# Layer 3 row buffers: fixed views of resident tiles for the gathered adjacency rows, the pool slots for the rounded copies, and the staging buffers of the final product

A Trainium2 kernel in Tile, reviewed for correctness before it was run.

## The reference

~~~python
import numpy as np
import jax
import jax.numpy as jnp
def _softmax(x, axis=-1):
    return jax.nn.softmax(x, axis=axis)
def _gelu(x):
    return jax.nn.gelu(x, approximate=True)
def _silu(x):
    return jax.nn.silu(x)
def _sigmoid(x):
    return jax.nn.sigmoid(x)
def _layernorm(x, axis=-1, eps=1e-5):
    m = jnp.mean(x, axis=axis, keepdims=True)
    v = jnp.var(x, axis=axis, keepdims=True)
    return (x - m) / jnp.sqrt(v + eps)
def _scatter_add(tgt, idx, src, axis=0):
    return tgt.at[idx].add(src)
def _segment_sum(src, seg, n):
    return jax.ops.segment_sum(src, seg, n)
kernel_name = 'mk_adj_preln_d4_adj_128_7f21da'
def setup_inputs(seed: int = 0):
    np.random.seed(seed)
    _w = jnp.asarray
    def _rec_inputs():
        import jax
        import jax.numpy as jnp
        _gk = jax.random.key(seed)
        x = -9.29e-05 + 0.1 * jax.random.normal(jax.random.fold_in(_gk, 1), (2708, 128), jnp.float32)
        _w = (1.0 + jnp.arange(2708, dtype=jnp.float32)) ** -0.5
        _w = _w / _w.mean()
        _pij = jnp.clip(0.0014771 * _w[:, None] * _w[None, :], 0.0, 1.0)
        _a = jax.random.uniform(jax.random.fold_in(_gk, 2), (2708, 2708)) < _pij
        _a = jnp.logical_or(_a, jnp.eye(2708, dtype=bool))
        _af = _a.astype(jnp.float32)
        adj = _af
        return x, adj
    x, adj = _rec_inputs()
    def _L0_gnn_setup():
        import jax, jax.numpy as jnp
        import numpy as np
        N = 8192
        IN_DIM = 128
        OUT_DIM = 128
        DENSITY = 0.01
        key = jax.random.key(seed)
        kx, ka, kw, ks, kd = jax.random.split(key, 5)
        x = jax.random.normal(kx, (N, IN_DIM), dtype=jnp.float32) * 0.1
        adj_matrix = (jax.random.uniform(ka, (N, N)) < DENSITY).astype(jnp.float32)
        adj_matrix = jnp.maximum(adj_matrix, jnp.eye(N, dtype=jnp.float32))
        weight = jax.random.normal(kw, (OUT_DIM, IN_DIM), dtype=jnp.float32) * 0.05
        att_src = jax.random.normal(ks, (1, OUT_DIM), dtype=jnp.float32) * 0.1
        att_dst = jax.random.normal(kd, (1, OUT_DIM), dtype=jnp.float32) * 0.1
        return {'x': x, 'adj_matrix': adj_matrix, 'weight': weight, 'att_src': att_src, 'att_dst': att_dst}
    _L0_gnn_all = _L0_gnn_setup()
    _L0_gnn_in = {k: v for k, v in _L0_gnn_all.items() if k in ('weight', 'att_src', 'att_dst', )}
    del _L0_gnn_all
    def _L1_gnn_setup():
        import jax, jax.numpy as jnp
        import numpy as np
        N = 8192
        F = 128
        key = jax.random.key(seed)
        k1, k2, k3 = jax.random.split(key, 3)
        x = jax.random.normal(k1, (N, F), dtype=jnp.float32)
        adj = jax.random.uniform(k2, (N, N), dtype=jnp.float32)
        limit = float(np.sqrt(6.0 / (F + F)))
        weight = jax.random.uniform(k3, (F, F), dtype=jnp.float32, minval=-limit, maxval=limit)
        return {'x': x, 'adj': adj, 'weight': weight}
    _L1_gnn_all = _L1_gnn_setup()
    _L1_gnn_in = {k: v for k, v in _L1_gnn_all.items() if k in ('weight', )}
    del _L1_gnn_all
    def _L2_gnn_setup():
        import jax, jax.numpy as jnp
        import numpy as np
        N, C_IN, C_OUT = (8192, 128, 128)
        BN_EPS = 1e-05
        EDGE_PROB = 0.004
        key = jax.random.key(seed)
        k1, k2, k3, k4, k5, k6 = jax.random.split(key, 6)
        node_features = jax.random.normal(k1, (N, C_IN), dtype=jnp.float32)
        adjacency_matrix = (jax.random.uniform(k2, (N, N)) < EDGE_PROB).astype(jnp.float32)
        s = 1.0 / np.sqrt(C_IN)
        W_n = jax.random.uniform(k3, (C_OUT, C_IN), jnp.float32, -s, s)
        b_n = jax.random.uniform(k4, (C_OUT,), jnp.float32, -s, s)
        W_c = jax.random.uniform(k5, (C_OUT, C_IN), jnp.float32, -s, s)
        b_c = jax.random.uniform(k6, (C_OUT,), jnp.float32, -s, s)
        gamma = jnp.ones((C_OUT,), jnp.float32)
        beta = jnp.zeros((C_OUT,), jnp.float32)
        return {'node_features': node_features, 'adjacency_matrix': adjacency_matrix, 'W_n': W_n, 'b_n': b_n, 'W_c': W_c, 'b_c': b_c, 'gamma': gamma, 'beta': beta}
    _L2_gnn_all = _L2_gnn_setup()
    _L2_gnn_in = {k: v for k, v in _L2_gnn_all.items() if k in ('W_n', 'b_n', 'W_c', 'b_c', 'gamma', 'beta', )}
    del _L2_gnn_all
    def _L3_gnn_setup():
        import jax, jax.numpy as jnp
        import numpy as np
        N_NODE = 4096
        N_FEA_IN = 128
        N_FEA_OUT = 128
        key = jax.random.key(seed)
        k_x, k_a, k_w, k_att = jax.random.split(key, 4)
        stdv_w = 1.0 / np.sqrt(N_FEA_OUT)
        stdv_a = 1.0 / np.sqrt(2 * N_FEA_OUT)
        X = jax.random.normal(k_x, (N_NODE, N_FEA_IN), dtype=jnp.float32)
        A = jax.random.uniform(k_a, (N_NODE, N_NODE), dtype=jnp.float32)
        W = jax.random.uniform(k_w, (N_FEA_IN, N_FEA_OUT), minval=-stdv_w, maxval=stdv_w, dtype=jnp.float32)
        a = jax.random.uniform(k_att, (1, 2 * N_FEA_OUT), minval=-stdv_a, maxval=stdv_a, dtype=jnp.float32)
        return {'X': X, 'A': A, 'W': W, 'a': a}
    _L3_gnn_all = _L3_gnn_setup()
    _L3_gnn_in = {k: v for k, v in _L3_gnn_all.items() if k in ('W', 'a', )}
    del _L3_gnn_all
    return {
        "x": x,
        "adj": adj,
        "L0_gnn_weight": _L0_gnn_in["weight"],
        "L0_gnn_att_src": _L0_gnn_in["att_src"],
        "L0_gnn_att_dst": _L0_gnn_in["att_dst"],
        "L1_gnn_weight": _L1_gnn_in["weight"],
        "L2_gnn_W_n": _L2_gnn_in["W_n"],
        "L2_gnn_b_n": _L2_gnn_in["b_n"],
        "L2_gnn_W_c": _L2_gnn_in["W_c"],
        "L2_gnn_b_c": _L2_gnn_in["b_c"],
        "L2_gnn_gamma": _L2_gnn_in["gamma"],
        "L2_gnn_beta": _L2_gnn_in["beta"],
        "L3_gnn_W": _L3_gnn_in["W"],
        "L3_gnn_a": _L3_gnn_in["a"],
    }
def reference(x, adj, L0_gnn_weight, L0_gnn_att_src, L0_gnn_att_dst, L1_gnn_weight, L2_gnn_W_n, L2_gnn_b_n, L2_gnn_W_c, L2_gnn_b_c, L2_gnn_gamma, L2_gnn_beta, L3_gnn_W, L3_gnn_a):
    import jax
    import jax.numpy as jnp
    def _L0_gnn_ref(x, adj_matrix, weight, att_src, att_dst):
        import jax, jax.numpy as jnp
        import numpy as np
        N = 8192
        IN_DIM = 128
        OUT_DIM = 128
        DENSITY = 0.01
        H = x @ weight.T
        alpha_src = jnp.sum(H * att_src[0], axis=-1)
        alpha_dst = jnp.sum(H * att_dst[0], axis=-1)
        C = alpha_src[None, :] + alpha_dst[:, None]
        Tau = adj_matrix.T * jnp.exp(jnp.maximum(0.2 * C, C))
        att_weights = Tau / jnp.sum(Tau, axis=1, keepdims=True)
        Z = adj_matrix.T * att_weights @ H
        return Z
    def _L1_gnn_ref(x, adj, weight):
        import jax, jax.numpy as jnp
        import numpy as np
        N = 8192
        F = 128
        n = adj.shape[0]
        adj_hat = adj + jnp.eye(n, dtype=adj.dtype)
        deg = jnp.sum(adj_hat, axis=1)
        d_inv_sqrt = (deg + 1e-08) ** (-0.5)
        support = d_inv_sqrt[:, None] * adj_hat * d_inv_sqrt[None, :]
        out = jnp.matmul(jnp.matmul(support, x), weight)
        return jax.nn.relu(out)
    def _L2_gnn_ref(node_features, adjacency_matrix, W_n, b_n, W_c, b_c, gamma, beta):
        import jax, jax.numpy as jnp
        import numpy as np
        N, C_IN, C_OUT = (8192, 128, 128)
        BN_EPS = 1e-05
        EDGE_PROB = 0.004
        deg = adjacency_matrix.sum(axis=1, keepdims=True)
        deg = jnp.where(deg == 0, jnp.ones_like(deg), deg)
        agg = adjacency_matrix.T @ node_features / deg
        h = agg @ W_n.T + b_n + node_features @ W_c.T + b_c
        mu = h.mean(axis=0)
        var = ((h - mu) ** 2).mean(axis=0)
        h_norm = (h - mu) * jax.lax.rsqrt(var + BN_EPS)
        return jax.nn.relu(gamma * h_norm + beta)
    def _L3_gnn_ref(X, A, W, a):
        import jax, jax.numpy as jnp
        import numpy as np
        N_NODE = 4096
        N_FEA_IN = 128
        N_FEA_OUT = 128
        XW = jnp.matmul(X, W)
        f = W.shape[1]
        s_col = jnp.matmul(XW, a[0, :f])
        s_row = jnp.matmul(XW, a[0, f:])
        Z1 = jax.nn.leaky_relu(s_row[:, None] + s_col[None, :], negative_slope=0.01)
        den = jnp.exp(Z1)
        num = jnp.matmul(A, den)
        att = jnp.where(num != 0, den / jnp.where(num != 0, num, 1.0), 0.0)
        H = jnp.matmul(A, jnp.matmul(att, XW))
        return H
    h = jnp.maximum(_layernorm(x, axis=-1), 0.0)
    x = x + _L0_gnn_ref(h, adj, L0_gnn_weight, L0_gnn_att_src, L0_gnn_att_dst)
    h = jnp.maximum(_layernorm(x, axis=-1), 0.0)
    x = x + _L1_gnn_ref(h, adj, L1_gnn_weight)
    h = jnp.maximum(_layernorm(x, axis=-1), 0.0)
    x = x + _L2_gnn_ref(h, adj, L2_gnn_W_n, L2_gnn_b_n, L2_gnn_W_c, L2_gnn_b_c, L2_gnn_gamma, L2_gnn_beta)
    h = jnp.maximum(_layernorm(x, axis=-1), 0.0)
    x = x + _L3_gnn_ref(h, adj, L3_gnn_W, L3_gnn_a)
    return x
~~~

## The kernel before

This version deadlocked:

~~~text
DeadlockException: Deadlock detected!
Tile rows_2979 (needed by I-2982, InstDMACopy from kernel.py::403) is waiting for a slot of tag 'rows' (without tag= or offset=, a tile's tag is its name) of pool 'steps' (bufs=4); all of that tag's slots are held by rows_2847, rows_2854, rows_2861, rows_2868.
Tile hs_4445 (needed by I-4446, InstDMACopy from kernel.py::58) is waiting for a slot of tag 'hs' (without tag= or offset=, a tile's tag is its name) of pool 'big' (bufs=1); all of that tag's slots are held by hs_4373.
Tile hT_4453 (needed by I-4454, InstDMACopy from kernel.py::58) is waiting for a slot of tag 'hT' (without tag= or offset=, a tile's tag is its name) of pool 'big' (bufs=1); all of that tag's slots are held by hT_4381.
Tile row_b_4461 (needed by I-4462, InstDMACopy from kernel.py::58) is waiting for a slot of tag 'row_b' (without tag= or offset=, a tile's tag is its name) of pool 'big' (bufs=1); all of that tag's slots are held by row_b_4389.
If the tiles on a line above must be live at the same time, raise bufs= for their tag or give some of them another tag.
  line 1022, in kernel: with _tile.TileContext(nc) as tc:
~~~

Parts that the change does not touch are left out, as marked.

~~~python
from contextlib import ExitStack
import concourse.bass as bass
import concourse.tile as tile
from concourse import mybir
from concourse.masks import make_identity
from concourse._compat import with_exitstack
F32 = mybir.dt.float32
BF16 = mybir.dt.bfloat16
I32 = mybir.dt.int32
F32R = mybir.dt.float32r
AF = mybir.ActivationFunctionType
ALU = mybir.AluOpType
AX = mybir.AxisListType
@with_exitstack
def kernel_body(
    ctx: ExitStack,
    tc: tile.TileContext,
    x: bass.AP,
    adj: bass.AP,
    adj_t: bass.AP,
    w0: bass.AP,
    att_src: bass.AP,
# ... lines 23 to 33 left out
):
    nc = tc.nc
    P = 128
    N, D = x.shape
    assert D == P
    T = -(-N // P)
    TF = N // P
    NPAD = T * P
    TAIL = N - TF * P
    HALF = N // 2
    BW = 452
    CUTS = [0, BW, 2 * BW, HALF, HALF + BW, HALF + 2 * BW, N]
    BLK = list(zip(CUTS[:-1], CUTS[1:]))
    NB = len(BLK)
    NSTREAM, NKEEP = 4, 3
    E0 = [(c, min(c + 512, N)) for c in range(0, N, 512)]
    TILES = [range(c // P, min(c // P + 4, T)) for c, _ in E0]
    CUT = 3 * 512
    NLAST = 4
    def rows(t):
        return min(P, N - t * P)
    def fill(a, src, t):
        if rows(t) < P:
            nc.gpsimd.memset(a, 0.0)
# ... lines 58 to 63 left out
    dram = ctx.enter_context(tc.tile_pool(name="dram", bufs=1, space=bass.MemoryType.DRAM))
    const = ctx.enter_context(tc.tile_pool(name="const", bufs=1))
    big = ctx.enter_context(tc.tile_pool(name="big", bufs=1))
    small = ctx.enter_context(tc.tile_pool(name="small", bufs=2))
    stage = ctx.enter_context(tc.tile_pool(name="stage", bufs=4))
    ps_acc = ctx.enter_context(tc.tile_pool(name="ps_acc", bufs=1, space=bass.MemoryType.PSUM))
    ps = ctx.enter_context(tc.tile_pool(name="ps", bufs=2, space=bass.MemoryType.PSUM))
    def bank():
        return ps.tile([P, 512], F32, tag="bank", name="bank")
    def acc_bank(b):
        return ps_acc.tile([P, 512], F32, tag=f"acc{b}", name=f"acc{b}")
    xs = big.tile([P, T, D], F32, name="xs")
# ... lines 76 to 82 left out
    ident = const.tile([P, P], F32, name="ident")
    make_identity(nc, ident)
    ones = const.tile([P, P], F32, name="ones")
    nc.gpsimd.memset(ones, 1.0)
    neg_half = const.tile([P, T], F32, name="neg_half")
    nc.gpsimd.memset(neg_half, -0.5)
    def load(name, shape, src, queue):
        t = const.tile(shape, F32, name=name)
        queue.dma_start(t, src)
        return t
    def vectors(name, vs, queue):
        row = const.tile([len(vs), P], F32, name=name + "_r")
# ... lines 95 to 98 left out
        t = const.tile([P, len(vs)], F32, name=name)
# ... lines 100 to 103 left out
    def transposed(name, w):
        p = bank()
        nc.tensor.transpose(p[:, :P], w, ident)
        t = const.tile([P, P], F32, name=name)
        nc.vector.tensor_copy(t, p[:, :P])
        return t
    def with_scores(name, w_rhs, w_lhs, pair):
        e = const.tile([P, P + 2], F32, name=name)
# ... lines 112 to 115 left out
        spread = const.tile([P, 2, P], F32, name=name + "_s")
# ... lines 117 to 120 left out
    hn = big.tile([P, T, D], F32, name="hn")
    hT = big.tile([P, NPAD], F32, name="hT")
    hs = big.tile([P, T, P + 2], F32, name="hs")
    yT = big.tile([P, NPAD], F32, name="yT")
    row_a = big.tile([P, NPAD], F32, name="row_a")
    row_b = big.tile([P, NPAD], F32, name="row_b")
    nc.gpsimd.memset(yT[:, N:], 0.0)
    def inv_sqrt(dst, src, add):
        n = src.shape[-1]
        s = small.tile([P, T], F32, tag="isq", name="isq")
        nc.vector.tensor_scalar_add(s[:, :n], src, add)
        nc.gpsimd.tensor_tensor(dst, s[:, :n], neg_half[:, :n], ALU.pow)
    st = big.tile([P, T, 6], F32, name="st")
    mv = big.tile([P, T, 2], F32, name="mv")
    rstd = big.tile([P, T], F32, name="rstd")
    shift = big.tile([P, T], F32, name="shift")
# ... lines 137 to 189 left out
    with ExitStack() as stack:
        keep = stack.enter_context(tc.tile_pool(name="keep", bufs=1))
        stream = stack.enter_context(tc.tile_pool(name="stream", bufs=NSTREAM))
# ... lines 193 to 195 left out
        edge_pool = tc.tile_pool(name="edge", bufs=3)
        edge = edge_pool.__enter__()
        def load_rows(src, t):
            if src is adj and t >= T - NKEEP:
                a = kept[t] = keep.tile([P, N], F32, tag=f"keep{t}", name=f"keep{t}")
            else:
                pool = pools[0]
                pools.append(pools.pop(0))
                a = pool.tile([P, N], F32, tag="a", name="a")
# ... lines 205 to 218 left out
        e_hi = const.tile([P, T], F32, name="e_hi")
        e_lo = const.tile([P, T], F32, name="e_lo")
        e_neg = const.tile([P, T], F32, name="e_neg")
# ... lines 222 to 224 left out
        pick = const.tile([P, len(E0), len(E0)], F32, name="pick")
# ... lines 226 to 228 left out
        deg = const.tile([P, T], F32, name="deg")
# ... lines 230 to 233 left out
        def degrees(t, a):
            row_sum = nc.scalar.activation(hT[:, :N], a, AF.Identity, accum_out=deg[:, t : t + 1])
            if t < 3:
                tc.keep_in_program_order(row_sum)
        for t in range(T):
            a = load_rows(adj, t)
            rest = t >= T - 2
            rhs = (yT, row_b)[t % 2]
            for h, (h0, h1) in enumerate(((0, CUT), (CUT, N))):
                w = h1 - h0
                tau = edge.tile([P, w], F32, tag=f"tau{h}", name=f"tau{h}", bufs=3)
# ... lines 245 to 254 left out
                held[h] = tau
                if not rest:
                    aggregate(hs[:, t, :P], rhs, accs, t == 0, False, range(3 * h, 3 * h + 3))
                if t % 3 or t == TF:
                    for b in range(3 * h, 3 * h + 3):
                        lo, hi = E0[b]
                        nc.tensor.matmul(
                            den[: len(E0), : hi - lo],
                            pick[:, b, :],
                            tau[:, lo - h0 : hi - h0],
                            start=(ndone == 0),
                            stop=(t == T - 1 and b == NB - 1),
                        )
                        ndone += 1
# ... lines 269 to 285 left out
        deg1 = const.tile([P, T], F32, name="deg1")
        nc.vector.tensor_scalar_add(deg1, deg, 1.0)
        dis = const.tile([P, T], F32, name="dis")
        inv_sqrt(dis, deg1, 1e-8)
        den_sb = small.tile([8, 512], F32, tag="den_sb", name="den_sb", bufs=1)
        nc.vector.tensor_copy(den_sb[: len(E0)], den[: len(E0), :])
        dent = bank()
        for q in range(4):
            nc.tensor.transpose(dent[:, q * 8 : q * 8 + len(E0)], den_sb[: len(E0), cols(q)], ident[: len(E0), : len(E0)])
        rden = small.tile([P, 4, 8], F32, tag="rden", name="rden", bufs=1)
        nc.vector.reciprocal(rden[:, :, : len(E0)], dent[:, :32].rearrange("p (q b) -> p q b", b=8)[:, :, : len(E0)])
        for b in range(NB):
            for t in (T - 2, T - 1):
                aggregate(hs[:, t, :P], (yT, row_b)[t % 2], accs, False, t == T - 1, [b])
            evacuate(b, hT, accs[b])
            p = bank()
            turned(p, hT, TILES[b], True)
            for q, t in enumerate(TILES[b]):
                r = rows(t)
                nc.vector.scalar_tensor_tensor(
                    xs[:r, t, :], p[:r, cols(q)], rden[:r, q, b : b + 1], xs[:r, t, :], ALU.mult, ALU.add
                )
            layernorm(b, hn, dis)
        edge_pool.__exit__(None, None, None)
        more = ctx2.enter_context(tc.tile_pool(name="more", bufs=3))
        pools = [stream] * NSTREAM + [more] * 3
        rdeg = const.tile([P, T], F32, name="rdeg")
        nc.vector.scalar_tensor_tensor(rdeg, deg, 0.0, deg, ALU.is_equal, ALU.add)
        nc.vector.reciprocal(rdeg, rdeg)
        rdeg_d = dram.tile([NPAD], F32, name="rdeg_d")
        nc.scalar.dma_start(rdeg_d.rearrange("(t p) -> p t", p=P), rdeg)
        nc.scalar.dma_start(row_a[:, :N], rdeg_d[:N].partition_broadcast(P))
        def load_plus_one(t):
            a = load_rows(adj_t, t)
            r = rows(t)
            nc.vector.tensor_add(a[:r, vcols(t)], a[:r, vcols(t)], ident[:r, :r])
            return a
        h2 = hs[:, :, :P]
        def finish1(b, acc):
            evacuate(b, yT, acc)
            n = len(TILES[b])
            p = bank()
            o = stage.tile([P, 4, P], F32, tag="o", name="o", bufs=2)
            for q, t in enumerate(TILES[b]):
                nc.tensor.matmul(p[:, cols(q)], yT[:, cols(t)], w1_sb, start=True, stop=True)
            for q, t in enumerate(TILES[b]):
                nc.scalar.activation(o[:, q, :], p[:, cols(q)], AF.Relu, scale=dis[:, t : t + 1])
            ts = slice(TILES[b][0], TILES[b][-1] + 1)
            nc.vector.tensor_add(xs[:, ts, :], xs[:, ts, :], o[:, :n, :])
            layernorm(b, h2)
        product(list(range(T)), lambda t: hn[:, t, :], load_plus_one, [4, 5, 0, 1, 2, 3], finish1)
        bias = small.tile([P, 1], F32, tag="bias", name="bias")
        nc.vector.tensor_add(bias, vecs[:, 0:1], vecs[:, 1:2])
        st2 = small.tile([P, NB, 6], F32, tag="st2", name="st2", bufs=1)
        tot = small.tile([P, 8], F32, tag="tot", name="tot", bufs=1)
        turns = list(range(NB))
        low = const.tile([P, T], F32, name="low")
        nc.gpsimd.memset(low, 0.0)
        unchecked = []
        def low_bits(t, a):
            junk = (yT, row_b)[t % 2][:, :N]
            bits = junk.bitcast(I32)
            m = nc.vector.tensor_scalar(bits, a.bitcast(I32), 0xFFF, None, ALU.bitwise_and)
            n = nc.scalar.activation(junk, bits, AF.Identity, accum_out=low[:, t : t + 1])
            if len(unchecked) > 1:
                tc.keep_in_program_order(m)
                tc.keep_in_program_order(n)
        def load_with_turn(t):
            a = kept[t] if t in kept else load_rows(adj, t)
            unchecked.append((t, a))
            if 3 <= t < TF - 2 or t == TF:
                for _ in range(min(2, len(unchecked))):
                    low_bits(*unchecked.pop(0))
            if t not in kept and turns:
                b = turns.pop(0)
                p = bank()
                turned(p, h2, TILES[b])
                nc.vector.tensor_copy(hT[:, spans(b)], p[:, : len(TILES[b]) * P])
            return a
        def finish2(b, acc):
            lo, hi = E0[b]
            nc.vector.tensor_mul(yT[:, lo:hi], acc[:, : hi - lo], row_a[:, lo:hi])
            p = bank()
            nc.tensor.matmul(p[:, : hi - lo], wc_t, hT[:, lo:hi], start=True, stop=False)
            nc.tensor.matmul(p[:, : hi - lo], wn_t, yT[:, lo:hi], start=False, stop=True)
            nc.scalar.activation(row_b[:, lo:hi], p[:, : hi - lo], AF.Identity, bias=bias)
            nc.vector.bn_stats(st2[:, b, :], row_b[:, lo:hi])
        order2 = [TF - 2, TF - 1] + list(range(TF - 2)) + [TF]
        product(order2, lambda t: h2[:, t, :], load_with_turn, range(NB), finish2)
        assert not unchecked
        nc.vector.bn_aggr(tot[:, 0:2], st2)
        inv_sqrt(tot[:, 4:5], tot[:, 1:2], 1e-5)
# ... lines 378 to 380 left out
    CH = P - 4
    NC = T
    NE = T
    NS = 2 * NE
    c_col, r_col = hs[:, :, P], hs[:, :, P + 1]
    xw_d = dram.tile([NPAD, D], F32, name="xw_d")
    pre_d = dram.tile([4 * NC, N], F32, name="pre_d")
    keepers = ctx.enter_context(tc.tile_pool(name="keepers", bufs=1))
    steps = ctx.enter_context(tc.tile_pool(name="steps", bufs=4))
    dflat = keepers.tile([P, max(2 * N, NS * P)], F32, name="dflat")
    dmat = dflat[:, : NS * P].rearrange("p (s q) -> p s q", q=P)
    xw_s = [keepers.tile([P, P], F32, name=f"xw{i}") for i in range(4)]
    xw_i = keepers.tile([P, NE], I32, name="xw_i")
    row_i = keepers.tile([P, NS], I32, name="row_i")
    pre_i = keepers.tile([P, NS], I32, name="pre_i")
    EVEN = CH // 16 * 16
    row_j = keepers.tile([16, NS], I32, name="row_j")
    c_rel = keepers.tile([P, NE], F32, name="c_rel")
    c_exp = keepers.tile([P, NE], F32, name="c_exp")
    r_exp = keepers.tile([P, T], F32, name="r_exp")
    flag = keepers.tile([1, 1], I32, name="flag")
    def gather(out, src, idx):
        return nc.gpsimd.indirect_dma_start(
            out=out,
            out_offset=None,
            in_=src,
            in_offset=bass.IndirectOffsetOnAxis(ap=idx, axis=0),
        )
    def regained(name, dtype):
        return big.tile([P, N], dtype, tag=name, name=name)
    def high_bits(dst, src):
        nc.vector.tensor_scalar(dst.bitcast(I32), src.bitcast(I32), -4096, None, ALU.bitwise_and)
    def gather_rows(a, s):
        gather(a[:EVEN, :], adj_t[:, :], row_i[:EVEN, s : s + 1])
        gather(a[EVEN:CH, :], adj_t[:, :], row_j[: CH - EVEN, s : s + 1])
        return a
    def fetch_xw(s):
        gather(xw_s[s % 4], xw_d[:, :], xw_i[:, s : s + 1])
    with tc.tile_pool(name="tab", bufs=1) as tab, tc.tile_pool(name="tabs", bufs=2) as tabs:
        def tt(name, shape, a, b, op, dtype=F32, tag=None):
            o = tab.tile(shape, dtype, tag=tag or name, name=name)
            nc.vector.tensor_tensor(o, a, b, op)
            return o
        def iota(name, shape, pattern, mult, base=0):
            o = const.tile(shape, F32, name=name)
# ... lines 426 to 428 left out
        by_ch = iota("by_ch", [P, NC + 1], [[CH, NC + 1]], 0)
        by_p = iota("by_p", [P, NE + 1], [[P, NE + 1]], 0)
        lane = iota("lane", [P, P], [[1, P]], 0)
        part = iota("part", [P, 1], [[0, 1]], 1)
        tile_base = iota("tile_base", [P, T], [[P, T]], 0)
        valid = const.tile([P, T], F32, name="valid")
        nc.vector.tensor_scalar(valid, node, float(N), None, ALU.is_lt)
        far = const.tile([P, T], F32, name="far")
        nc.vector.tensor_scalar(far, valid, -1.0, 3.0e4, ALU.add, ALU.mult)
        ones_b = const.tile([P, P], BF16, name="ones_b")
        nc.vector.memset(ones_b, 1.0)
        before = const.tile([P, P], BF16, name="before")
        nc.vector.tensor_scalar(before, lane, part, None, ALU.is_gt)
        first = const.tile([P, P], F32, name="first")
        nc.vector.memset(first, 0.0)
        nc.vector.memset(first[0:1, :], 1.0)
        is_lo = const.tile([P, 1], F32, name="is_lo")
        is_hi = const.tile([P, 1], F32, name="is_hi")
        for o, m in ((0, is_lo), (1, is_hi)):
            nc.vector.tensor_scalar(m, part, float(CH + o), None, ALU.is_equal)
            two = const.tile([P, 1], F32, name=f"two{o}")
            nc.vector.tensor_scalar(two, part, float(CH + 2 + o), None, ALU.is_equal)
            nc.vector.tensor_add(m, m, two)
        slope_hi = const.tile([P, 1], F32, name="slope_hi")
        nc.vector.tensor_scalar(slope_hi, is_lo, -0.99, 1.0, ALU.mult, ALU.add)
        slope_lo = const.tile([P, 1], F32, name="slope_lo")
        nc.vector.tensor_scalar(slope_lo, is_hi, 0.99, 0.01, ALU.mult, ALU.add)
        tiny = const.tile([P, 1], F32, name="tiny")
        nc.vector.memset(tiny, 1e-18)
        r_of = tab.tile([P, T], F32, name="r_of")
        rowsum = tab.tile([P, T], F32, name="rowsum")
        nc.vector.memset(rowsum, 0.0)
        pick_b = const.tile([P, NB, NB], BF16, name="pick_b")
        nc.vector.tensor_copy(pick_b, pick)
        none_b = const.tile([P, NB], BF16, name="none_b")
# ... lines 464 to 469 left out
        for b in range(NB):
            lo, hi = E0[b]
            n = len(TILES[b])
            ts = slice(TILES[b][0], TILES[b][-1] + 1)
            nc.scalar.activation(yT[:, lo:hi], row_b[:, lo:hi], AF.Relu, bias=tot[:, 6:7], scale=tot[:, 5:6])
            p = acc_bank(b % 2)
            turned(p, yT, TILES[b], True)
            f = len([t for t in TILES[b] if t < TF])
            nc.vector.tensor_add(
                xs[:, ts.start : ts.start + f, :].rearrange("p t d -> p (t d)"),
# ... lines 480 to 482 left out
            if f < n:
                nc.vector.tensor_add(xs[:TAIL, TF, :], xs[:TAIL, TF, :], p[:TAIL, cols(f)])
            layernorm(b, hn)
            p = acc_bank(2 + b % 2)
            turned(p, hn, TILES[b])
            nc.scalar.copy(hT[:, spans(b)], p[:, : n * P])
            t0 = done
            while done < T and min(done + 3, T) <= ts.stop:
                project(w3_ext, done, bank())
                done += 3
# ... lines 493 to 495 left out
            for c in range(new.start, new.stop, 3):
                m = min(3, new.stop - c)
                diag = tabs.tile([P, 4, P], F32, tag="diag", name="diag")
# ... lines 499 to 507 left out
                )
                nc.scalar.copy(row_b[:, c * P : (c + m) * P], p[:, : m * P])
        nc.scalar.dma_start(xw_d.rearrange("(t p) d -> p t d", p=P), hs[:, :, :P])
        for c in range(0, T, 3):
            m = min(3, T - c)
            own = tabs.tile([P, 3, P], BF16, tag="own", name="own", bufs=1)
            tie = tabs.tile([P, 3, P], BF16, tag="tie", name="tie", bufs=1)
            mine = row_b[:, c * P : (c + m) * P].rearrange("p (t q) -> p t q", q=P)
            theirs = r_of[:, c : c + m, None].to_broadcast([P, m, P])
            nc.vector.tensor_tensor(own[:, :m], mine, theirs, ALU.is_gt)
# ... lines 518 to 520 left out
            for q in range(m):
                t = c + q
                r = rows(t)
                if t:
                    bits = tabs.tile([P, N], BF16, tag="bits", name="bits")
                    nc.vector.tensor_scalar(
                        bits[:r, : t * P], row_b[:r, : t * P], r_of[:r, t : t + 1], None, ALU.is_gt
                    )
                    nc.scalar.activation(
# ... lines 530 to 541 left out
        rk_sb = tab.tile([8, 512], F32, name="rk_sb")
# ... lines 543 to 546 left out
        below = tab.tile([P, T], F32, name="below")
        nc.vector.tensor_sub(below, tile_base, rowsum)
        rank = tab.tile([P, T], F32, name="rank")
# ... lines 550 to 560 left out
        r_low = tab.tile([P, T], F32, name="r_low")
        nc.scalar.activation(r_low, r_of, AF.Exp, scale=0.01)
        nc.vector.tensor_scalar_mul(row_a[:, :N], row_b[:, :N], -0.99)
        def over(x, n):
            return x[:, :, None].to_broadcast([P, T, n])
# ... lines 566 to 568 left out
        wts = tab.tile([P, T, 2 * NC], F32, name="wts")
        lt = tt("lt", [P, T, NC], over(rank, NC), along(by_ch[:, :NC], NC), ALU.is_lt, tag="w3")
        nc.vector.tensor_mul(wts[:, :, :NC], lt, over(r_low, NC))
        nc.vector.tensor_mul(wts[:, :, NC:], ge[:, :, 1:], over(r_exp, NC))
        accs = [acc_bank(b) for b in range(3)]
        def sums(t):
            r = rows(t)
            if t < NEARLY:
                a = early_rows[t]
            elif t in LATER:
                a = regained(LATER[t], F32)
            else:
                a = steps.tile([P, N], F32, tag="rows", name="rows")
            nc.sync.dma_start(a[:r, :], adj_t[t * P : t * P + r, :])
            for b in range(3):
                for h in range(2):
                    lo, hi = BLK[b + 3 * h]
                    nc.tensor.matmul(
                        accs[b][64 * h : 64 * h + 2 * NC, : hi - lo],
                        wts[:r, t, :],
                        a[:r, lo:hi],
                        start=(t == 0),
                        stop=(t == T - 1),
                    )
        early_rows = [dflat[:, :N], dflat[:, N : 2 * N], hn.rearrange("p t d -> p (t d)")[:, :N], yT[:, :N]]
        NEARLY = len(early_rows)
        LATER = {NEARLY + 4: "hs", T - 3: "hT", T - 2: "row_b"}
        for t in range(NEARLY):
            sums(t)
        ohc = tt("ohc", [P, T, NC], ge[:, :, :NC], ge[:, :, 1:], ALU.subtract)
        nth = tab.tile([P, T], F32, name="nth")
        nc.vector.tensor_reduce(nth, ge[:, :, 1:NC], AX.X, ALU.add)
        slot = tab.tile([P, T], F32, name="slot")
        nc.vector.scalar_tensor_tensor(slot, nth, float(-CH), rank, ALU.mult, ALU.add)
        def pieces(name, x, n):
            out = []
            for i in range(n):
                h = tab.tile([P, T], BF16, name=f"{name}{i}")
                nc.vector.tensor_copy(h, x)
                out.append(h)
                if i < n - 1:
                    rest = tab.tile([P, T], F32, name=f"{name}r{i}")
# ... lines 611 to 613 left out
        def placed(name, onehot, lanes, groups, p):
            w = len(sum(groups, [])) * NC
            hs_ = lanes[:, : T * P].rearrange("p (t q) -> p t q", q=P)
            nc.vector.tensor_tensor(hs_, along(lane, P), over(slot, P), ALU.is_equal)
            lo = 0 if name == "k" else 5 * NC * T
            rhs = row_b.bitcast(BF16)[:, lo : lo + T * w].rearrange("p (t s) -> p t s", s=w)
            for i, v in enumerate(sum(groups, [])):
                nc.vector.tensor_mul(rhs[:, :, i * NC : (i + 1) * NC], onehot, over(v, NC))
            for t in range(T):
                nc.tensor.matmul(p[:, :w], hs_[:, t, :], rhs[:, t, :], start=(t == 0), stop=(t == T - 1))
        def joined(dst, p, at, n):
            if n == 1:
                nc.vector.tensor_copy(dst, p[:, at * NC : (at + 1) * NC])
            else:
                nc.vector.tensor_reduce(
                    dst, p[:, at * NC : (at + n) * NC].rearrange("p (i b) -> p b i", b=NC), AX.X, ALU.add
# ... lines 630 to 634 left out
        p = acc_bank(3)
        placed("k", ohc, hT.bitcast(BF16)[:, :NPAD], [r_p, node_p], p)
        ktab = tab.tile([P, 2 * NC], F32, name="ktab")
        joined(ktab[:, :NC], p, 0, 3)
# ... lines 639 to 641 left out
        edges = tab.tile([P, NC], F32, name="edges")
        nc.vector.tensor_copy(edges, p[:, :NC])
        gej = tab.tile([P, T, NC + 1], F32, name="gej")
# ... lines 645 to 651 left out
        many = tab.tile([P, NC], F32, name="many")
# ... lines 653 to 663 left out
        def row(name, n=NC):
            return tab.tile([P, n], F32, name=name)
# ... lines 666 to 750 left out
        nc.vector.tensor_reduce(chunk1, gej[:, :, :NC], AX.X, ALU.add)
        gs = tt("gs", [P, T, NE + 1], over(pos, NE + 1), along(by_p, NE + 1), ALU.is_ge, tag="ge")
        ohst = tt("ohst", [P, T, NE], gs[:, :, :NE], gs[:, :, 1:], ALU.subtract, tag="w2")
        step = row("step", T)
        nc.vector.tensor_reduce(step, gs[:, :, 1:], AX.X, ALU.add)
        nc.vector.scalar_tensor_tensor(slot, step, float(-P), pos, ALU.mult, ALU.add)
        chunk_p = pieces("chunk_p", chunk1, 1)
        p = acc_bank(4)
        placed("j", ohst, hT.bitcast(BF16)[:, NPAD:], [c_p, node_p, chunk_p], p)
        c_tab = row("c_tab", NE)
        joined(c_tab, p, 0, 3)
        node_f = row("node_f", NE)
        joined(node_f, p, 3, 2)
        nc.vector.tensor_copy(xw_i, node_f)
        c_chunk = row("c_chunk", NE)
        joined(c_chunk, p, 5, 1)
        nc.scalar.activation(c_exp, c_tab, AF.Exp)
        nc.vector.scalar_tensor_tensor(c_exp, c_chunk, 0.0, c_exp, ALU.is_gt, ALU.mult)
        nc.vector.tensor_scalar_mul(c_rel, c_tab, -0.99)
        for s in range(3):
            fetch_xw(s)
        sel = yT[:, : NS * NC].rearrange("p (e h b) -> p e h b", h=2, b=NC)
        sel_v = yT[:, NS * NC : 2 * NS * NC].rearrange("p (e h b) -> p e h b", h=2, b=NC)
        nc.vector.tensor_tensor(sel[:, :, 1, :], square(lane[:, 1 : NE + 1]), square_t(order), ALU.is_equal)
        early = tt("early", [P, NE, NC], square(lane[:, :NE]), square_t(order), ALU.is_ge, tag="w3")
        nc.vector.tensor_mul(early, early, square_t(n_own))
        at_e = row("at_e")
        nc.vector.tensor_reduce(at_e, early, AX.X, ALU.add)
        nc.vector.scalar_tensor_tensor(at_e, lane[:, :NE], float(P), at_e, ALU.mult, ALU.subtract)
        row_end = row("row_end")
        nc.vector.tensor_scalar(t_key, inrow, -1.0, -far_down, ALU.add, ALU.mult)
# ... lines 782 to 786 left out
        def pick(name, x):
            nc.vector.tensor_mul(sel_v, sel, x[:, None, None, :].to_broadcast([P, NE, 2, NC]))
            o = tab.tile([P, NE, 2], F32, name=name)
            nc.vector.tensor_reduce(o, sel_v, AX.X, ALU.add)
# ... lines 791 to 794 left out
        up = tab.tile([P, 1], F32, name="up")
# ... lines 796 to 798 left out
        second = tab.tile([P, NE], F32, name="second")
# ... lines 800 to 802 left out
        c_two = tab.tile([P, NE, 2], F32, name="c_two")
# ... lines 804 to 814 left out
        FIRST = 28
        def densities(s0):
            n = min(4, NS - s0)
            diag = tabs.tile([P, 4, P], F32, tag="diag", name="diag")
            z = dmat[:, s0 : s0 + n, :]
            lower = tabs.tile([P, 4, P], F32, tag="lower", name="lower", bufs=1)
# ... lines 821 to 837 left out
        low_all = tab.tile([P, 1], F32, name="low_all")
        nc.vector.tensor_reduce(low_all, low, AX.X, ALU.add)
        p = acc_bank(4)
        nc.tensor.matmul(p[:1, :1], low_all, ones[:, 0:1], start=True, stop=True)
        flag_f = tab.tile([1, 1], F32, name="flag_f")
        nc.vector.tensor_scalar(flag_f, p[:1, :1], 0.0, None, ALU.is_gt)
        nc.vector.tensor_copy(flag, flag_f)
        for t in range(NEARLY, T):
            sums(t)
        fetched = {s: gather_rows(steps.tile([P, N], F32, tag="rows", name="rows"), s) for s in range(4)}
        for s0 in range(FIRST, NS, 4):
            densities(s0)
        flat = hn.rearrange("p t d -> p (t d)")
        pre_hi = yT[:, :HALF]
        pre_lo = yT[:, HALF : 2 * HALF]
        with tc.high_priority():
            for b in range(3):
                lo, hi = BLK[b]
                nc.scalar.copy(flat[: 2 * NC, lo:hi], accs[b][: 2 * NC, : hi - lo])
# ... lines 857 to 859 left out
                nc.vector.tensor_sub(pre_lo[:w, lo:hi], flat[:w, lo:hi], pre_hi[:w, lo:hi])
            for o, part_sb in ((0, pre_hi), (2 * NC, pre_lo)):
                for h, queue in enumerate((nc.sync, nc.scalar)):
                    queue.dma_start(
                        pre_d[o : o + 2 * NC, h * HALF : (h + 1) * HALF], part_sb[64 * h : 64 * h + 2 * NC, :HALF]
                    )
    def carry(s, a):
        gather(a[CH:, :], pre_d[:, :], pre_i[: P - CH, s : s + 1])
        return a
    def fetch(s):
        return carry(s, gather_rows(steps.tile([P, N], F32, tag="rows", name="rows"), s))
    fetched = {s: carry(s, a) for s, a in fetched.items()}
    def rest(exact, stack3):
        rows_of = dict(fetched)
        accs = [acc_bank(b) for b in range(NB)]
        done = {}
        def spread_values(s):
            xw, e = done.pop(s)
            for b, (lo, hi) in enumerate(E0):
                m = nc.tensor.matmul(accs[b][:, : hi - lo], xw, e[:, lo:hi], start=(s == 0), stop=(s == NE - 1))
                tc.keep_in_program_order(m)
        with tc.tile_pool(name="att", bufs=2) as attp:
            terms = {}
            def fetch_step(s):
                for q in (2 * s, 2 * s + 1):
                    if s < NE and q not in rows_of:
                        rows_of[q] = fetch(q)
            def halved(q):
                a = rows_of.pop(q)
                r = regained(("hs", "hT", "row_b", "yT")[q % 4], F32R)
                m = nc.scalar.copy(r, a) if q % 2 else nc.vector.tensor_copy(r, a)
                tc.keep_in_program_order(m)
                return r
            def densities_of(q):
                d_hi = attp.tile([P, P], F32R, tag=f"d_hi{q % 2}", name="d_hi")
                d_lo = attp.tile([P, P], F32R, tag=f"d_lo{q % 2}", name="d_lo")
                tc.keep_in_program_order(nc.vector.tensor_copy(d_hi, dmat[:, q, :]))
                tc.keep_in_program_order(nc.vector.tensor_sub(d_lo, dmat[:, q, :], d_hi))
                return [d_hi, d_lo]
            nc.scalar.preload_act_table_set("natural_log_exp_and_others")
            if exact:
                moving = {q: halved(q) for q in range(2)}
                weights = {q: densities_of(q) for q in range(2)}
            for s in range(NE):
                if s >= 3:
                    fetch_xw(s)
                fetch_step(s + 2)
                xw = xw_s[s % 4]
                tc.keep_in_program_order(nc.vector.tensor_scalar_mul(xw, xw, c_exp[:, s : s + 1]))
                e = attp.tile([P, N], F32, tag="e", name="e")
                ln = attp.tile([P, N], F32, tag="ln", name="ln", bufs=1)
                tc.keep_in_program_order(
                    nc.vector.tensor_scalar(e, row_a[:, :N], c_rel[:, s : s + 1], 0.0, ALU.add, ALU.max)
                )
                halves = (2 * s, 2 * s + 1)
                if exact:
                    products = [(d, moving[q]) for q in halves for d in weights[q]]
                    if s + 1 < NE:
                        weights = {q + 2: densities_of(q + 2) for q in halves}
                else:
                    products = [(dmat[:, q, :], rows_of.pop(q)) for q in halves]
                beg = 0
                for b, (lo, hi) in enumerate(E0):
                    num = bank()
                    for i, (d, a) in enumerate(products):
                        m = nc.tensor.matmul(
                            num[:, : hi - lo], d, a[:, lo:hi], start=(i == 0), stop=(i == len(products) - 1)
                        )
                        tc.keep_in_program_order(m)
                    tc.keep_in_program_order(
                        nc.scalar.activation(ln[:, lo:hi], num[:, : hi - lo], AF.Ln, bias=tiny)
                    )
                    if b in (2, 4, 5):
                        tc.keep_in_program_order(nc.vector.tensor_sub(e[:, beg:hi], e[:, beg:hi], ln[:, beg:hi]))
                        beg = hi
                if exact and s + 1 < NE:
                    moving = {q + 2: halved(q + 2) for q in halves}
                tc.keep_in_program_order(nc.scalar.activation(e, e, AF.Exp))
                done[s] = (xw, e)
                if s:
                    spread_values(s - 1)
            spread_values(NE - 1)
        scale = small.tile([P, T], F32, tag="scale", name="scale")
        nc.vector.scalar_tensor_tensor(scale, deg, 0.0, r_exp, ALU.not_equal, ALU.mult)
        if exact:
            split = stack3.enter_context(tc.tile_pool(name="split", bufs=1))
            y_hi = split.tile([P, T, D], F32R, name="y_hi")
            y_lo = big.tile([P, T, D], F32R, tag="hn", name="y_lo")
        y_t = big.tile([P, NPAD], F32, tag="yT", name="yT")
        for b in range(NB):
            evacuate(b, y_t, accs[b])
            p = bank()
            turned(p, y_t, TILES[b], True)
            for q, t in enumerate(TILES[b]):
                y, by = p[:, cols(q)], scale[:, t : t + 1]
                if exact:
                    nc.vector.tensor_scalar_mul(y_hi[:, t, :], y, by)
                    nc.vector.scalar_tensor_tensor(y_lo[:, t, :], y, by, y_hi[:, t, :], ALU.mult, ALU.subtract)
                else:
                    nc.vector.tensor_scalar_mul(hn[:, t, :], y, by)
        def finish3(b, acc):
            evacuate(b, y_t, acc)
            p = bank()
            turned(p, y_t, TILES[b], True)
            t0 = TILES[b][0]
            f = len([t for t in TILES[b] if t < TF])
            nc.vector.tensor_add(
                xs[:, t0 : t0 + f, :].rearrange("p t d -> p (t d)"),
                xs[:, t0 : t0 + f, :].rearrange("p t d -> p (t d)"),
                p[:, : f * P],
            )
            nc.sync.dma_start(
                out[t0 * P : (t0 + f) * P, :].rearrange("(t p) d -> p t d", p=P), xs[:, t0 : t0 + f, :]
            )
            if f < len(TILES[b]):
                nc.vector.tensor_add(xs[:TAIL, TF, :], xs[:TAIL, TF, :], p[:TAIL, cols(f)])
                nc.sync.dma_start(out[TF * P :, :], xs[:TAIL, TF, :])
        def y_of(t):
            return [y_hi[:, t, :], y_lo[:, t, :]] if exact else [hn[:, t, :]]
        with tc.tile_pool(name="late", bufs=2) as late:
            def spare(t, dtype):
                if t % 5 < 3:
                    return regained(("hs", "hT", "row_b")[t % 5], dtype)
                return late.tile([P, N], dtype, tag="rows", name="rows")
            def load_rows(t):
                if not exact and t % 9 >= 4:
                    return fill(spare(t % 9 - 4, F32), adj_t, t)
                a = fill(steps.tile([P, N], F32, tag="rows", name="rows"), adj_t, t)
                if exact:
                    r = spare(t, F32R)
                    tc.keep_in_program_order(nc.vector.tensor_copy(r, a))
                    return r
                return a
            product(list(range(T)), y_of, load_rows, range(NB), finish3)
    some_low = nc.values_load(flag[0:1, 0:1], min_val=0, max_val=1, skip_runtime_bounds_check_because="0 or 1")
    with tc.If(some_low > 0) as general:
        with ExitStack() as s3:
            rest(False, s3)
    with general.Else():
        with ExitStack() as s3:
            rest(True, s3)
_INS = [
    "x", "adj", "adj_t", "L0_gnn_weight", "L0_gnn_att_src", "L0_gnn_att_dst", "L1_gnn_weight", "L2_gnn_W_n",
    "L2_gnn_b_n", "L2_gnn_W_c", "L2_gnn_b_c", "L2_gnn_gamma", "L2_gnn_beta", "L3_gnn_W", "L3_gnn_a",
]
_OUTS = [((2708, 128), "float32")]
def kernel(**inputs):
    import numpy as _np
    import concourse.bacc as _bacc
    import concourse.tile as _tile
    from concourse import mybir as _mybir
    from concourse.bass_utils import run_bass_kernel_spmd as _run
    nc = _bacc.Bacc("TRN2", target_bir_lowering=False, num_devices=1)
    inputs = dict(inputs, adj_t=_np.asarray(inputs["adj"]).T)
    arrays, args = {}, []
    for name in _INS:
        a = _np.ascontiguousarray(inputs[name])
        arrays[f"in_{name}_dram"] = a
        args.append(nc.dram_tensor(f"in_{name}_dram", a.shape, _mybir.dt.from_np(a.dtype), kind="ExternalInput").ap())
    for i, (shape, dtype) in enumerate(_OUTS):
        dt = _mybir.dt.from_np(_np.dtype(dtype))
        args.append(nc.dram_tensor(f"out_{i}_dram", shape, dt, kind="ExternalOutput").ap())
    with _tile.TileContext(nc) as tc:
        kernel_body(tc, *args)
    r = _run(nc, [arrays], core_ids=[0])
    got = tuple(r.results[0][f"out_{i}_dram"] for i in range(len(_OUTS)))
    return got[0]
~~~

## The change

The gathered adjacency rows of the attention loop are used by both the `If` and the `Else` branch, so they now live in four resident buffers (`hT`, `row_b`, `hs`, `yT`) addressed as views, step `q` taking `regained[q % 4]`. The four `steps` slots then serve the F32R copies in the exact branch and part of the streaming in the general one. `dflat` is used again after the loop for the transposed result and one more staging row, and `y_lo` moves into the `split` pool. No tile of `steps` is then shared between the two branches.

~~~diff
--- before.py
+++ after.py
@@ -405,10 +405,9 @@
             out_offset=None,
             in_=src,
             in_offset=bass.IndirectOffsetOnAxis(ap=idx, axis=0),
         )
-    def regained(name, dtype):
-        return big.tile([P, N], dtype, tag=name, name=name)
+    regained = [b[:, :N] for b in (hT, row_b, hs.rearrange("p t w -> p (t w)"), yT)]
     def high_bits(dst, src):
         nc.vector.tensor_scalar(dst.bitcast(I32), src.bitcast(I32), -4096, None, ALU.bitwise_and)
     def gather_rows(a, s):
         gather(a[:EVEN, :], adj_t[:, :], row_i[:EVEN, s : s + 1])
@@ -575,9 +574,9 @@
             r = rows(t)
             if t < NEARLY:
                 a = early_rows[t]
             elif t in LATER:
-                a = regained(LATER[t], F32)
+                a = regained[LATER[t]]
             else:
                 a = steps.tile([P, N], F32, tag="rows", name="rows")
             nc.sync.dma_start(a[:r, :], adj_t[t * P : t * P + r, :])
             for b in range(3):
@@ -591,9 +590,9 @@
                         stop=(t == T - 1),
                     )
         early_rows = [dflat[:, :N], dflat[:, N : 2 * N], hn.rearrange("p t d -> p (t d)")[:, :N], yT[:, :N]]
         NEARLY = len(early_rows)
-        LATER = {NEARLY + 4: "hs", T - 3: "hT", T - 2: "row_b"}
+        LATER = {NEARLY + 4: 2, T - 3: 0, T - 2: 1}
         for t in range(NEARLY):
             sums(t)
         ohc = tt("ohc", [P, T, NC], ge[:, :, :NC], ge[:, :, 1:], ALU.subtract)
         nth = tab.tile([P, T], F32, name="nth")
@@ -843,9 +842,10 @@
         nc.vector.tensor_scalar(flag_f, p[:1, :1], 0.0, None, ALU.is_gt)
         nc.vector.tensor_copy(flag, flag_f)
         for t in range(NEARLY, T):
             sums(t)
-        fetched = {s: gather_rows(steps.tile([P, N], F32, tag="rows", name="rows"), s) for s in range(4)}
+        for q in range(3):
+            gather_rows(regained[q], q)
         for s0 in range(FIRST, NS, 4):
             densities(s0)
         flat = hn.rearrange("p t d -> p (t d)")
         pre_hi = yT[:, :HALF]
@@ -865,11 +865,12 @@
                     )
     def carry(s, a):
         gather(a[CH:, :], pre_d[:, :], pre_i[: P - CH, s : s + 1])
         return a
-    def fetch(s):
-        return carry(s, gather_rows(steps.tile([P, N], F32, tag="rows", name="rows"), s))
-    fetched = {s: carry(s, a) for s, a in fetched.items()}
+    def fetch(q):
+        return carry(q, gather_rows(regained[q % 4], q))
+    fetched = {q: carry(q, regained[q]) for q in range(3)}
+    fetched[3] = fetch(3)
     def rest(exact, stack3):
         rows_of = dict(fetched)
         accs = [acc_bank(b) for b in range(NB)]
         done = {}
@@ -885,9 +886,9 @@
                     if s < NE and q not in rows_of:
                         rows_of[q] = fetch(q)
             def halved(q):
                 a = rows_of.pop(q)
-                r = regained(("hs", "hT", "row_b", "yT")[q % 4], F32R)
+                r = steps.tile([P, N], F32R, tag="rows", name="rows")
                 m = nc.scalar.copy(r, a) if q % 2 else nc.vector.tensor_copy(r, a)
                 tc.keep_in_program_order(m)
                 return r
             def densities_of(q):
@@ -902,9 +903,10 @@
                 weights = {q: densities_of(q) for q in range(2)}
             for s in range(NE):
                 if s >= 3:
                     fetch_xw(s)
-                fetch_step(s + 2)
+                if exact:
+                    fetch_step(s + 2)
                 xw = xw_s[s % 4]
                 tc.keep_in_program_order(nc.vector.tensor_scalar_mul(xw, xw, c_exp[:, s : s + 1]))
                 e = attp.tile([P, N], F32, tag="e", name="e")
                 ln = attp.tile([P, N], F32, tag="ln", name="ln", bufs=1)
@@ -931,22 +933,24 @@
                     )
                     if b in (2, 4, 5):
                         tc.keep_in_program_order(nc.vector.tensor_sub(e[:, beg:hi], e[:, beg:hi], ln[:, beg:hi]))
                         beg = hi
-                if exact and s + 1 < NE:
+                if not exact:
+                    fetch_step(s + 2)
+                elif s + 1 < NE:
                     moving = {q + 2: halved(q + 2) for q in halves}
                 tc.keep_in_program_order(nc.scalar.activation(e, e, AF.Exp))
                 done[s] = (xw, e)
                 if s:
                     spread_values(s - 1)
             spread_values(NE - 1)
         scale = small.tile([P, T], F32, tag="scale", name="scale")
         nc.vector.scalar_tensor_tensor(scale, deg, 0.0, r_exp, ALU.not_equal, ALU.mult)
+        y_t = dflat[:, :NPAD]
         if exact:
             split = stack3.enter_context(tc.tile_pool(name="split", bufs=1))
             y_hi = split.tile([P, T, D], F32R, name="y_hi")
-            y_lo = big.tile([P, T, D], F32R, tag="hn", name="y_lo")
-        y_t = big.tile([P, NPAD], F32, tag="yT", name="yT")
+            y_lo = split.tile([P, T, D], F32R, name="y_lo")
         for b in range(NB):
             evacuate(b, y_t, accs[b])
             p = bank()
             turned(p, y_t, TILES[b], True)
@@ -975,22 +979,24 @@
                 nc.vector.tensor_add(xs[:TAIL, TF, :], xs[:TAIL, TF, :], p[:TAIL, cols(f)])
                 nc.sync.dma_start(out[TF * P :, :], xs[:TAIL, TF, :])
         def y_of(t):
             return [y_hi[:, t, :], y_lo[:, t, :]] if exact else [hn[:, t, :]]
-        with tc.tile_pool(name="late", bufs=2) as late:
-            def spare(t, dtype):
-                if t % 5 < 3:
-                    return regained(("hs", "hT", "row_b")[t % 5], dtype)
-                return late.tile([P, N], dtype, tag="rows", name="rows")
+        with tc.tile_pool(name="late", bufs=1) as late:
+            spare = [*regained, dflat[:, NPAD : NPAD + N], None]
             def load_rows(t):
-                if not exact and t % 9 >= 4:
-                    return fill(spare(t % 9 - 4, F32), adj_t, t)
-                a = fill(steps.tile([P, N], F32, tag="rows", name="rows"), adj_t, t)
-                if exact:
-                    r = spare(t, F32R)
-                    tc.keep_in_program_order(nc.vector.tensor_copy(r, a))
-                    return r
-                return a
+                n = len(spare) + (0 if exact else 4)
+                if t % n < len(spare):
+                    a = spare[t % n]
+                    if a is None:
+                        a = late.tile([P, N], F32, tag="rows", name="rows")
+                    fill(a, adj_t, t)
+                else:
+                    a = fill(steps.tile([P, N], F32, tag="rows", name="rows"), adj_t, t)
+                if not exact:
+                    return a
+                r = steps.tile([P, N], F32R, tag="rows", name="rows")
+                tc.keep_in_program_order(nc.vector.tensor_copy(r, a))
+                return r
             product(list(range(T)), y_of, load_rows, range(NB), finish3)
     some_low = nc.values_load(flag[0:1, 0:1], min_val=0, max_val=1, skip_runtime_bounds_check_because="0 or 1")
     with tc.If(some_low > 0) as general:
         with ExitStack() as s3:
~~~

## The check

The check is the build for the chip, then a run in the instruction-level simulator with its race detector on. The run must end, and the outputs must be finite and agree with the reference within bounds. The ways it can end:

A. it passes
B. a data race: two accesses to the same memory (SBUF, PSUM or DRAM) that nothing orders, a PSUM bank conflict among them
C. a semaphore race: a wait that different increments can meet, or an increment or clear that is not ordered with a wait and can change what the wait sees
D. deadlock or hang: instructions wait on each other for ever, whether the build finds the cycle, the simulator stops, or the run times out
E. NaN or inf turns up in an output or on the way
F. wrong values: finite, but they differ from the reference by more than the check allows
G. a read of memory that was never written or still holds another tile's data, or an access out of bounds
H. the build refuses the kernel: no space, an operand or instruction that the hardware rules do not allow, or a check of the builder such as low-precision accumulation
I. the chip stops the program with an error

## The review, before the run

**Why the old version stuck.** `fetched` held four `steps` tiles that both branches read. None could be released inside the `If`, yet `fetch_step` asked for a fifth. The gathered rows are now views, so `fetch` takes no slot.

**Ring of gathered rows, exact branch.** Before the loop, `halved(0)` and `halved(1)` consume `regained[0]` and `regained[1]`.
- Trip s calls `fetch_step(s + 2)`, which writes q = 2s+4 and 2s+5. These land in the buffers of q = 2s and 2s+1.
- Those were copied out by `halved` at the end of trip s-1, or before the loop for s = 0. Each write therefore follows its last read in program order, and Tile orders the pair.
- At s = 0, `moving` takes q = 2, 3 from `fetched`. At s = 1 it takes 4, 5, fetched in trip 0. The guard `s < NE` stops the fetches at q = 43.

**General branch.** The matmuls read the views directly. `fetch_step(s + 2)` now comes after them, so the overwrite follows the reads.

**First fill.** `LATER` maps 8 to `hs`, 19 to `hT` and 20 to `row_b`, as before. `gather_rows(regained[q], q)` follows those matmuls. `yT` carries `pre_hi` and `pre_lo` until the stores to `pre_d`, and `fetch(3)` comes after them. Partitions 0–111, 112–123 and 124–127 are each written by one gather, so `halved` reads nothing unwritten.

**Slots of `steps`.** In the loop, r(2s), r(2s+1), r(2s+2) and r(2s+3) are live: four of four. r(2s+4) waits for trip s's matmuls, which are already issued. In the final exact product every load takes one F32R `rows` slot. If `product` keeps the last `NLAST = 4` tiles for finishing bank by bank, that is exactly four. The old code had five buffers here. The body of `product` is not shown, so this is the thinnest margin.

**Staging.** Exact: six buffers, `t % 6`, each freed by a vector copy. General: `t % 10`, six buffers plus four `steps` slots. Tiles 18–21 use two `steps` slots, `hT` and `row_b`, with no overlap.

**`dflat`.** It has max(5416, 5632) = 5632 columns. `y_t` takes 0–2815 and the spare row 2816–5523, disjoint and in bounds. `dmat` is last read in the loop, and `evacuate` orders after it. Columns 2708–2815 of `y_t` keep densities that were written and should be finite. If `turned` reads them, they reach only padded rows, where `deg` should be 0, so `scale` is 0. `finish3` uses only `p[:TAIL]`.

**Space.** `att` takes about 36.6 KB per partition. `split` plus `late` is now 22.5 + 10.8 = 33.4 KB, opened after `att` closes, so the peak does not rise.

**Other pools.** `e` with two buffers, `ln` with one, and `d_hi`/`d_lo` with two per parity all free their previous holder in an earlier trip. `xw_s[s % 4]` is rewritten after `spread_values(s - 4)`.

**PSUM.** Six `acc` banks and two `bank` slots, unchanged. In `sums`, the two groups per bank sit on partitions 0–43 and 64–107, in different quadrants. The Trainium skill's PSUM page measures has_written clearing per bank and quadrant, so one group's start leaves the other alone.

**Dtypes.** Every F32R matmul operand (`r`, `d_hi`, `d_lo`, `y_hi`, `y_lo`) is still produced by an instruction that writes F32R. The high/low split is unchanged.

**Least trust.** First, the four-slot margin in the exact final product. Second, the unseen lines of `densities`, called for s0 ≥ 28 after `hs`, `hT` and `row_b` have been overwritten. The visible lines use only `dmat`, `diag` and `lower`, and the inputs it needs appear to be in `tab`.

Chances: A 0.73, B 0.04, C 0.01, D 0.09, E 0.02, F 0.05, G 0.03, H 0.02, I 0.01.

Forecast: A

## The result

The version passed the check.

## Why

**What the earlier try shows.** In the old code the four row tiles of `fetched` are made before `rest`. Inside `rest`, `fetch_step(s + 2)` then asks for more through `fetch`. The message puts the waiter, `rows_2979`, in a gather (kernel.py::403), and the four holders lie 7 numbers apart.

That spacing fits the old `fetched` loop. The waiter's first gather stands 3 numbers after its tile, so a tile plus two such gathers takes 7. A `sums` tile with its DMA and six matmuls would need at least 8. So the holders are very probably `fetched`'s tiles, made first in code, and the waiter a later `fetch` in `rest`.

The holders are read in both branches, so no release can fall before the waiter inside the `If`. The message does not spell out this last step. The `hs`, `hT` and `row_b` lines belong to the general branch's later product, the only place where `fill` loads those tags. They are probably stuck behind the first wait.

**Why the new one builds.** `gather_rows(regained[q % 4], q)` writes a view of a resident tile, so no gathered row holds a pool slot across the two branches. `y_t` and `y_lo` no longer ask `big` for a new tile either.

**Views follow program order.** A fresh tile kept each step's rows in a slot of their own until their last read. A view does not.
- In the exact branch, trip s writes q = 2s+4 and 2s+5 over q = 2s and 2s+1. `r = steps.tile(...)` in `halved` was filled from those before trip s began.
- In the general branch the matmuls read the view itself, so `if not exact: fetch_step(s + 2)` stands after them. Left at its old place, in trip 0 it would write q = 4 over q = 0 before `products` reads it, giving wrong values there. Not run.

**Slots in the loop.** At the end of trip s, r(2s) to r(2s+3) fill the four `steps` slots. r(2s+4) is made at the end of trip s+1, after r(2s)'s last matmul in trip s.

**Exact final product.** Every load takes one `steps` slot for `r`. Staging never does: `n` is `len(spare)`, so `t % n < len(spare)` always holds. Had staging also used `steps`, the tail could have run short. Not run.

**`dflat`.** It has 5632 columns. `y_t` takes 0–2815 and the spare row 2816–5523. The padded columns 2708–2815 of `y_t` still hold densities of q = 21, which the loop also read in a run that stayed finite. `fill` also clears the short tile (`nc.gpsimd.memset(a, 0.0)`), so padded rows meet zeros in the product.

**Not settled.** The reference's `adj` holds 0.0 and 1.0, whose low 12 bits are zero, so `low` sums to 0 and `some_low > 0` is false. The general branch was built but, on those inputs, not executed. Its values and races rest on reading alone. The bodies of `product`, `turned` and `densities` are partly or wholly absent. The pass says they fit the exact branch, not how.

## On a chip

The Trainium skill's page "ScalarE: Activation LUTs" measures `exp` up to 165 ULP off and says that a function absent from the active set gives wrong values without an error. The code preloads `natural_log_exp_and_others`, which that page lists as holding both, but no chip run is shown.

## The review in hindsight

The forecast was right. The review's most useful step was treating the new views as a ring and asking, in each branch separately, whether the write of q+4 follows the last read of q. That explains why `fetch_step` stands in two different places.

The slot count for `r(2s)` to `r(2s+3)` was also correct, and the final product was fairly named as the thinnest margin, since `product` is not printed.

One real gap: the review gave the general branch the same standing as the exact one and did not ask which of them runs. The masking with `0xFFF`, the `low` sum and the 0/1 adjacency show that the check's inputs lead to `Else`. A value fault in the general branch could have passed unseen.

A smaller one: for the padded columns of `y_t` the review leaned on `deg` being 0 in padded rows, from lines that are left out. The visible `memset` in `fill` closes that place more directly, provided the data are finite.

## What to carry to other kernels

When pool tiles that are read in both arms of an `If` are replaced by fixed views, the slot wait goes away, but program order now decides which data a reader sees. Check for each arm separately that every refill stands after the last read of the old contents. Count the remaining slots with the tiles that are live together, and work out from the inputs which arm the check really runs, since a pass says little about the values of the other.
